# A change to a kernel

A Trainium2 kernel in Tile for eight cores. Each change is traced through the code before it is run; then its result is given, and at the end why.

## The inputs

From the reference program:

~~~python
kernel_name = 'mk_prb_d2_jaxref_r8_5742ad'
~~~

The reference program's inputs, by name, type and shape, before any split over the cores:

~~~text
L0_attn_X: bfloat16 [2, 1024, 512]
L0_attn_Wq: bfloat16 [512, 512]
L0_attn_Wk: bfloat16 [512, 128]
L0_attn_Wv: bfloat16 [512, 128]
L0_attn_Wo: bfloat16 [512, 512]
L0_ffn_W: bfloat16 [512, 512]
L0_ffn_bias: bfloat16 [512]
L0_ffn_A: bfloat16 [16, 16, 512]
L0_ffn_Bf: bfloat16 [16, 512, 16]
L0_ffn_coeffs: bfloat16 [16]
L0_ffn_scales: bfloat16 [16]
L1_attn_bv_q: bfloat16 [4, 128]
L1_attn_bv_k: bfloat16 [4, 128]
L1_attn_bv_v: bfloat16 [4, 128]
L1_ffn_router_w: bfloat16 [512, 16]
L1_ffn_router_b: bfloat16 [16]
L1_ffn_router_bias: bfloat16 [16]
L1_ffn_ew1: bfloat16 [16, 512, 128]
L1_ffn_eb1: bfloat16 [16, 128]
L1_ffn_ew2: bfloat16 [16, 512, 128]
L1_ffn_eb2: bfloat16 [16, 128]
L1_ffn_ew3: bfloat16 [16, 128, 512]
L1_ffn_eb3: bfloat16 [16, 512]
L1_ffn_sw1: bfloat16 [512, 256]
L1_ffn_sb1: bfloat16 [256]
L1_ffn_sw2: bfloat16 [512, 256]
L1_ffn_sb2: bfloat16 [256]
L1_ffn_sw3: bfloat16 [256, 512]
L1_ffn_sb3: bfloat16 [512]
~~~

## The kernel

This version passes the check below. Parts that the changes do not touch are left out, as marked.

~~~python
from contextlib import ExitStack
import ml_dtypes
import numpy as np
import concourse.bass as bass
from concourse import mybir
F32 = mybir.dt.float32
BF16 = mybir.dt.bfloat16
I32 = mybir.dt.int32
ALU = mybir.AluOpType
ACTF = mybir.ActivationFunctionType
AX = mybir.AxisListType
GROUPS = [list(range(8))]
NEG = -1.0e30
SHIFT = 300.0
def input_shard_spec():
    eight = ("core_a", "core_b", "hbm")
    return {"L0_ffn_W": (eight, None), "L0_ffn_Bf": (None, eight, None)}
def _tables():
    j = np.arange(64)
    inv = 1.0 / 10000.0 ** (np.arange(8, dtype=np.float32) / 8)
    rope = np.zeros((8, 2, 128, 32), np.float32)
    small = np.zeros((8, 2, 128, 16), np.float32)
    diag = np.zeros((8, 128, 32), np.float32)
    p = np.arange(128)
    for r in range(8):
        for g in range(2):
# ... lines 27 to 33 left out
            key = np.tile(np.arange(8), 2)
# ... lines 35 to 52 left out
    return (
        np.ascontiguousarray(rope.transpose(0, 2, 1, 3)).reshape(8, 128, 64),
        masks.astype(bf),
        ident.astype(bf),
        er,
        bones.reshape(128, 256).astype(bf),
        iota,
    )
def kernel(tc, ins, outs):
    nc = tc.nc
    out = outs[0]
    pe, dve, act, pool, sp = nc.tensor, nc.vector, nc.scalar, nc.gpsimd, nc.sync
    tabs = [nc.inline_tensor(a, name=f"tab{i}") for i, a in enumerate(_tables())]
    rope_t, mask_t, ident_t, er_t, bones_t, iota_t = tabs
    ET = mybir.EngineType
    with ExitStack() as ctx:
        cst = ctx.enter_context(tc.tile_pool(name="cst", bufs=1))
        wk = ctx.enter_context(tc.tile_pool(name="wk", bufs=2))
        pp = ctx.enter_context(tc.tile_pool(name="pp", bufs=5))
        psS = ctx.enter_context(tc.tile_pool(name="psS", bufs=2, space=bass.MemoryType.PSUM))
        psM = ctx.enter_context(tc.tile_pool(name="psM", bufs=2, space=bass.MemoryType.PSUM))
        psO = ctx.enter_context(tc.tile_pool(name="psO", bufs=1, space=bass.MemoryType.PSUM))
        psY = ctx.enter_context(tc.tile_pool(name="psY", bufs=1, space=bass.MemoryType.PSUM))
        ctx.enter_context(tc.manual_schedule(engines={ET.PE, ET.DVE, ET.Activation, ET.SP, ET.Pool}))
        pid = nc.sync.partition_id()
        def sb(shape, dt, name, tag=None, bufs=1):
            return cst.tile(shape, dt, name=name, tag=tag or name, bufs=bufs)
        early = tc.tile_pool(name="early", bufs=1)
        ea = early.__enter__()
        late = []
        def eb(shape, dt, name, tag=None, bufs=1):
            return ea.tile(shape, dt, name=name, tag=tag or name, bufs=bufs)
        def lb(shape, dt, name, tag=None, bufs=1):
            if not late:
                early.__exit__(None, None, None)
                late.append(ctx.enter_context(tc.tile_pool(name="late", bufs=1, reuse_waits="tile")))
            return late[0].tile(shape, dt, name=name, tag=tag or name, bufs=bufs)
        def mtile(shape, dt):
            return psM.tile(shape, dt, name="m", tag="m")
        heavy = []
        def load(out_ap, in_ap, depth=None):
            ins_ = sp.dma_start(out=out_ap, in_=in_ap)
            if depth:
                if len(heavy) >= depth:
                    tc.add_manual_dep(
                        ins_.ins, heavy[-depth].ins.name,
                        mybir.DependencyInfo(mybir.DependencyClass.Sync, mybir.DependencyReason.DATA), reason="queue depth")
                heavy.append(ins_)
            return ins_
        xq = [eb([128, 512], BF16, f"xq{g}") for g in range(2)]
        xr = ins["L0_attn_X"][:, :, :].rearrange("b (i r) d -> r b i d", r=8)
        ident = sb([128, 128], BF16, "ident")
        wkv = eb([128, 2, 4, 128], BF16, "wkv")
        rope = eb([128, 64], F32, "rope")
        wq = eb([128, 4, 512], BF16, "wq")
        maskb = sb([128, 64], BF16, "maskb")
        idhalf = sb([128, 128], BF16, "idhalf")
        def load_x(g):
            for b in range(2):
                sp.dma_start(
                    out=xq[g][64 * b : 64 * b + 64, :], in_=xr[bass.ds(pid, 1), b, 64 * g : 64 * g + 64, :].rearrange("o i d -> (o i) d"))
        act.dma_start(out=ident[:], in_=ident_t[:, :])
        load_x(0)
        act.dma_start(out=wkv[:, 0], in_=ins["L0_attn_Wk"][:, :].rearrange("(p k) n -> p k n", k=4))
        act.dma_start(out=wkv[:, 1], in_=ins["L0_attn_Wv"][:, :].rearrange("(p k) n -> p k n", k=4))
        load_x(1)
        sp.dma_start(out=wq[:], in_=ins["L0_attn_Wq"][:, :].rearrange("(p k) n -> p k n", k=4))
        sp.dma_start(out=rope[:], in_=rope_t[bass.ds(pid, 1), :, :].rearrange("o p f -> (o p) f"))
        sp.dma_start(out=maskb[:], in_=mask_t[bass.ds(pid, 1), :, :].rearrange("o p f -> (o p) f"))
        qs = [eb([128, 2, 4, 4, 32], BF16, f"qs{g}") for g in range(2)]
        ks = [eb([128, 8, 32], BF16, f"ks{g}") for g in range(2)]
        vp = [sb([128, 2, 4, 8, 32], BF16, f"vp{g}") for g in range(2)]
        nhalf = sb([128, 1], F32, "nhalf")
        btile = sb([1, 18, 2, 128], BF16, "btile")
        ones1 = sb([1, 128], BF16, "ones1")
        b3 = sb([32, 512], BF16, "b3")
        ones = sb([128, 1], BF16, "ones")
        gm = [sb([128, 8], F32, f"gm{g}") for g in range(2)]
        gt = [sb([128, 32], BF16, f"gt{g}") for g in range(2)]
        pool.memset(nhalf[:], -0.5)
        half = sb([128, 1], BF16, "half")
        pool.memset(half[:], 0.5)
        def clear_kq(g):
            dve.memset(ks[g][:], 0.0)
            dve.memset(ks[g][:, :, 16:17], 1.0)
            dve.memset(qs[g][:], 0.0)
        def clear_v(g, eng):
            eng.memset(vp[g][:], 0.0)
            eng.memset(vp[g][:, :, :, :, 16:17], 1.0)
        clear_kq(0)
        kz = eb([128, 2, 4, 16], BF16, "kz")
        wz = sb([128, 512], BF16, "wz")
        dve.memset(wz[:], 0.0)
        def warm(n):
            wp = psS.tile([128, 2, 512], F32, name="S", tag="S")
            for i in range(n):
                pe.matmul(wp[:, i % 2, :], wz[:, 0:128], wz[:], start=True, stop=True, skip_group_check=True)
        def dm(n, place="Y"):
            wp = (psY if place == "Y" else psO).tile([128, 512], F32, name="dm", tag=place)
            for i in range(n):
                pe.matmul(wp[:], wz[:, 0:128], wz[:], start=True, stop=True, skip_group_check=True)
        warm(14)
        dve.memset(kz[:], 0.0)
        clear_v(0, dve)
        clear_kq(1)
        pool.memset(ones[:], 1.0)
        for g in range(2):
            pool.memset(gm[g][:], -3.0e38)
            pool.memset(gt[g][:], 0.0)
            pool.memset(gt[g][:, 16:17], 1.0)
        pool.memset(ones1[:], 1.0)
        pool.memset(b3[:], 0.0)
        pool.tensor_tensor(out=idhalf[:], in0=ident[:], in1=half[:].to_broadcast([128, 128]), op=ALU.mult)
        xn = [eb([128, 512], BF16, f"xn{g}") for g in range(2)]
        xnT = [eb([128, 4, 128], BF16, f"xnT{g}") for g in range(2)]
        vown = [eb([128, 128], BF16, f"vown{g}") for g in range(2)]
        kown = [eb([128, 2, 128], BF16, f"kown{g}") for g in range(2)]
        kg = [eb([128, 8, 2, 128], BF16, f"kg{g}") for g in range(2)]
        vg = [eb([128, 8, 128], BF16, f"vg{g}") for g in range(2)]
        kr = [sb([128, 2, 2, 4, 8, 16], BF16, f"kr{g}") for g in range(2)]
        qT0 = [eb([128, 2, 4, 128], BF16, f"qT0{g}") for g in range(2)]
        qT = [sb([128, 2, 4, 128], BF16, f"qT{g}") for g in range(2)]
        cmax = [eb([128, 8, 4], F32, f"cmax{g}") for g in range(2)]
        xF = [sb([128, 512], F32, f"xF{g}") for g in range(2)]
        x1 = [sb([128, 512], F32, f"x1{g}") for g in range(2)]
        def ln_bn(x_ap, name):
            st = wk.tile([128, 6], F32, name=name + "_st")
            dve.bn_stats(out=st[:], in_=x_ap)
            return st
        def ln_rs(st, name):
            mv = wk.tile([128, 2], F32, name=name + "_mv")
            dve.bn_aggr(out=mv[:], in_=st[:])
            ve = wk.tile([128, 1], F32, name=name + "_ve")
            dve.tensor_scalar(out=ve[:], in0=mv[:, 1:2], scalar1=1e-5, scalar2=None, op0=ALU.add)
            rs = wk.tile([128, 1], F32, name=name + "_rs")
            pool.tensor_tensor(out=rs[:], in0=ve[:], in1=nhalf[:], op=ALU.pow)
            return mv, rs
        def ln_stats(x_ap, name):
            return ln_rs(ln_bn(x_ap, name), name)
        def ln_apply(x_ap, out_ap, mv, rs):
            dve.tensor_scalar(out=out_ap, in0=x_ap, scalar1=mv[:, 0:1], scalar2=rs[:], op0=ALU.subtract, op1=ALU.mult)
        def xn_transpose(g):
            tp = mtile([128, 4, 128], BF16)
            xv = xn[g][:].rearrange("p (c k) -> p k c", k=4)
            for c in range(4):
                pe.transpose(tp[:, c, :], xv[:, c, :], ident[:])
            act.copy(out=xnT[g][:], in_=tp[:])
        def do_rope(src, n, g, outs4, name, hold=None):
            cosA = rope[:, 32 * g : 32 * g + 16]
            sinA = rope[:, 32 * g + 16 : 32 * g + 32]
            t1 = ea.tile([128, n, 16], F32, name=name + "_t1", tag="rt1", bufs=2)
            t2 = ea.tile([128, n, 16], F32, name=name + "_t2", tag="rt2", bufs=2)
            s3 = src.rearrange("p (h d) -> p h d", d=16)
            dve.tensor_tensor(out=t1[:], in0=s3, in1=cosA.unsqueeze(1).to_broadcast([128, n, 16]), op=ALU.mult)
            dve.tensor_tensor(out=t2[:, :, 0:8], in0=s3[:, :, 8:16], in1=sinA[:, 0:8].unsqueeze(1).to_broadcast([128, n, 8]), op=ALU.mult)
            dve.tensor_tensor(out=t2[:, :, 8:16], in0=s3[:, :, 0:8], in1=sinA[:, 8:16].unsqueeze(1).to_broadcast([128, n, 8]), op=ALU.mult)
            if hold is not None:
                hold.append(lambda: outs4(t1, t2))
                return
            outs4(t1, t2)
        def kv_proj(g):
            kv = mtile([128, 2, 128], F32)
            for n in range(2):
                for c in range(4):
                    pe.matmul(kv[:, n, :], xnT[g][:, c, :], wkv[:, n, c, :], start=(c == 0), stop=(c == 3))
            return kv
        def k_rope(g, kv):
            def fin(t1, t2):
                dve.tensor_tensor(out=ks[g][:, :, 0:16], in0=t1[:], in1=t2[:], op=ALU.add)
            do_rope(kv[:, 0, :], 8, g, fin, "rk")
            act.copy(out=vown[g][:], in_=kv[:, 1, :])
        def k_transpose(g):
            tp = mtile([128, 2, 128], BF16)
            for h in range(2):
                pe.transpose(tp[:, h, :], ks[g][:, 4 * h : 4 * h + 4, :].rearrange("p k d -> p (k d)"), ident[:])
            act.copy(out=kown[g][:], in_=tp[:])
        def kv_gather(g):
            with tc.collective(replica_groups=GROUPS, shared_outs=[kg[g][:], vg[g][:]], sems=2) as cc:
                i1 = cc.remote_dma_broadcast_einops(
                    kg[g][:].rearrange("p r h i -> p r (h i)"), kown[g][:].rearrange("p h i -> p (h i)"),
                    remote_sem=cc.sems[0], repeat="R p f -> S p R f")
                i2 = cc.remote_dma_broadcast_einops(
                    vg[g][:], vown[g][:], remote_sem=cc.sems[1], repeat="R (k r) f -> S (R r) k f", sizes={"r": 16})
                cc.wait_inc(cc.sems[0], i1, acquire=[kg[g][:]])
                cc.wait_inc(cc.sems[1], i2, acquire=[vg[g][:]])
        def k_unpack(g, b, hs=(0, 1)):
            for h in hs:
                dve.tensor_copy(
                    out=kr[g][:, b, h].rearrange("p k r i -> p r k i"),
                    in_=kg[g][:, :, h, 64 * b : 64 * b + 64].rearrange("p r (k i) -> p r k i", k=4))
        def v_unpack(g):
            dve.tensor_copy(
                out=vp[g][:, :, :, :, 0:16].rearrange("p b k h d -> p (b k) h d"),
                in_=vg[g][:].rearrange("p k (h d) -> p k h d", d=16))
        def q_transpose(g, dst, h, eng):
            tp = mtile([128, 4, 128], BF16)
            for gg in range(4):
                pe.transpose(tp[:, gg, :], qs[g][:, h, gg, :, :].rearrange("p s d -> p (s d)"), ident[:])
            if eng is act:
                act.copy(out=dst[:, h], in_=tp[:])
            else:
                dve.tensor_copy(out=dst[:, h], in_=tp[:])
        def q_proj(g):
            qp = (psO, psY)[g].tile([128, 512], F32, name="qp", tag="OY"[g])
            for c in range(4):
                pe.matmul(qp[:], xnT[g][:, c, :], wq[:, c, :], start=(c == 0), stop=(c == 3))
            return qp
        def q_rope(g, qp, hold=None):
            def fin(t1, t2):
                for h in range(2):
                    o4 = qs[g][:, h, :, :, 0:16].rearrange("p g s d -> p s g d")
                    a4 = t1[:, 16 * h : 16 * h + 16, :].rearrange("p (s g) d -> p s g d", s=4)
                    b4 = t2[:, 16 * h : 16 * h + 16, :].rearrange("p (s g) d -> p s g d", s=4)
                    dve.tensor_tensor(out=o4, in0=a4, in1=b4, op=ALU.add)
            do_rope(qp[:], 32, g, fin, "rq", hold)
        def first_keys():
            for s in range(4):
                rows = slice(32 * s, 32 * s + 32)
                dve.tensor_copy(
                    out=kz[rows, :, s, :].rearrange("p h (b r) -> p h b r", b=2),
                    in_=kg[0][rows, :, :, :].rearrange("p r h (b i) -> p h b r i", b=2)[:, :, :, :, 0])
        def shift_scores(g):
            S = mtile([128, 8, 64], F32)
            pe.matmul(
                S[:].rearrange("p a (s k) -> p (a s) k", s=4), ident[:],
                maskb[:, 16 * g : 16 * g + 16].unsqueeze(1).to_broadcast([128, 32, 16]),
                start=True, stop=False, skip_group_check=True)
            for hg in range(8):
                pe.matmul(
                    S[:, hg, :], qT0[g][:, hg // 4, hg % 4, :], kz[:, hg // 4].rearrange("p s k -> p (s k)"),
                    start=False, stop=True, skip_group_check=True)
            return S
        def shift_write(g, h, S):
            hs = slice(4 * h, 4 * h + 4)
            dve.tensor_reduce(
                out=cmax[g][:, hs], in_=S[:, hs].rearrange("p a (s k) -> p a s k", s=4), axis=AX.X, op=ALU.max)
            dve.tensor_scalar(
                out=qs[g][:, h, :, :, 16], in0=cmax[g][:, hs], scalar1=SHIFT, scalar2=-1.0, op0=ALU.add, op1=ALU.mult)
        ws = eb([64, 512], BF16, "ws")
        load(ws[:], ins["L0_ffn_W"][:, :])
        bfs = eb([64, 16, 16], BF16, "bfs")
        load(bfs[:], ins["L0_ffn_Bf"][:, :, :].rearrange("e o r -> o e r"))
        amat = eb([128, 2, 512], BF16, "amat")
        load(amat[:], ins["L0_ffn_A"][:, :, :].rearrange("(c e) r d -> (e r) c d", c=2))
        er = eb([16, 256], F32, "er")
        load(er[:], er_t[:, :])
        cw = eb([16, 2], BF16, "cw")
        load(cw[:, 0:1], ins["L0_ffn_coeffs"][:].unsqueeze(1))
        load(cw[:, 1:2], ins["L0_ffn_scales"][:].unsqueeze(1))
        biasB = eb([128, 512], BF16, "biasB")
        load(biasB[:], ins["L0_ffn_bias"][:].partition_broadcast(128))
        wfo = eb([128, 4, 64], BF16, "wfo")
        wfg = eb([128, 8, 4, 64], BF16, "wfg")
        wer = eb([128, 2], F32, "wer")
        bft = eb([128, 2, 64], BF16, "bft")
        def ffn_a():
            wps = mtile([128, 2], F32)
            for c in range(2):
                pe.matmul(wps[:, c : c + 1], er[:, c * 128 : (c + 1) * 128], cwf[:], start=True, stop=True)
            dve.tensor_copy(out=wer[:], in_=wps[:])
        def ffn_b():
            tpb = mtile([128, 2, 64], BF16)
            for c in range(2):
                pe.transpose(tpb[:, c, :], bfs[:, 8 * c : 8 * c + 8, :].rearrange("o e r -> o (e r)"), ident[0:64, 0:64])
            for c in range(2):
                dve.tensor_scalar(out=bft[:, c, :], in0=tpb[:, c, :], scalar1=wer[:, c : c + 1], scalar2=None, op0=ALU.mult)
# ... lines 319 to 330 left out
                return
            dve.tensor_copy(out=wfo[:], in_=wf[:])
            with tc.collective(replica_groups=GROUPS, shared_outs=[wfg[:]], sems=1) as cc:
                i1 = cc.remote_dma_broadcast_einops(
                    wfg[:].rearrange("p r d o -> p r (d o)"), wfo[:].rearrange("p d o -> p (d o)"),
                    remote_sem=cc.sems[0], repeat="R p f -> S p R f")
                cc.wait_inc(cc.sems[0], i1, acquire=[wfg[:]])
        def ffn_x(g, half):
            fp = mtile([128, 256], F32)
            cs = slice(256 * half, 256 * half + 256)
            for c in range(4):
                pe.matmul(fp[:].rearrange("p (r o) -> p r o", r=4), xnT[g][:, c, :], wfg[:, 4 * half : 4 * half + 4, c, :], start=(c == 0), stop=(c == 3))
            dve.tensor_tensor(out=xF[g][:, cs], in0=fp[:], in1=xF[g][:, cs], op=ALU.add)
        bn0 = ln_bn(xq[0][:], "ln0")
        mv0, rs0 = ln_rs(bn0, "ln0")
        bn1 = ln_bn(xq[1][:], "ln0")
        ln_apply(xq[0][:], xn[0][:], mv0, rs0)
        mv1, rs1 = ln_rs(bn1, "ln0")
        xn_transpose(0)
        ln_apply(xq[1][:], xn[1][:], mv1, rs1)
        kv0 = kv_proj(0)
        k_rope(0, kv0)
        xn_transpose(1)
        qp0 = q_proj(0)
        k_transpose(0)
        kv_gather(0)
        q_rope(0, qp0)
        kv1 = kv_proj(1)
        k_rope(1, kv1)
        qp1 = q_proj(1)
        warm(2)
        q_transpose(0, qT0[0], 0, act)
        q_transpose(0, qT0[0], 1, act)
        k_transpose(1)
        warm(3)
        first_keys()
        k_unpack(0, 0, (0,))
        S0 = shift_scores(0)
        kv_gather(1)
        later = []
        q_rope(1, qp1, later)
        warm(2)
        shift_write(0, 0, S0)
        q_transpose(0, qT[0], 0, act)
        shift_write(0, 1, S0)
        q_transpose(0, qT[0], 1, act)
        later[0]()
        k_unpack(0, 0, (1,))
        v_unpack(0)
        k_unpack(0, 1)
        clear_v(1, pool)
        cwf = eb([16, 1], F32, "cwf")
        pool.tensor_tensor(out=cwf[:], in0=cw[:, 0:1], in1=cw[:, 1:2], op=ALU.mult)
        for g in range(2):
            pool.tensor_tensor(out=xF[g][:], in0=xq[g][:], in1=biasB[:], op=ALU.add)
        gate_u = eb([1, 16], BF16, "gate_u")
        sp.dma_start(out=gate_u[:], in_=kg[1][0:1, 7, 0, 0:16])
        D = 4
        wo = sb([128, 4, 512], BF16, "wo")
        load(wo[:], ins["L0_attn_Wo"][:, :].rearrange("(k p) n -> p k n", p=128), D)
        bvB = eb([128, 512], BF16, "bvB")
        load(bvB[:], ins["L1_attn_bv_v"][:, :].rearrange("h d -> (h d)").partition_broadcast(128), D)
        bvT = eb([128, 3, 4], BF16, "bvT")
        for n, nm in enumerate(("q", "k", "v")):
            load(bvT[:, n, :], ins["L1_attn_bv_" + nm][:, :].rearrange("h d -> d h"), D)
        rw = sb([128, 4, 16], BF16, "rw")
        load(rw[:], ins["L1_ffn_router_w"][:, :].rearrange("(p k) n -> p k n", k=4), D)
        rbB = sb([128, 2, 16], BF16, "rbB")
        load(rbB[:, 0, :], ins["L1_ffn_router_b"][:].partition_broadcast(128), D)
        load(rbB[:, 1, :], ins["L1_ffn_router_bias"][:].partition_broadcast(128), D)
        iota = sb([1, 16], F32, "iota")
        load(iota[:], iota_t[:, :], D)
        for n, (ebn, sbn) in enumerate((("L1_ffn_eb1", "L1_ffn_sb1"), ("L1_ffn_eb2", "L1_ffn_sb2"))):
            load(btile[:, 0:16, n, :], ins[ebn][:, :].unsqueeze(0), D)
            load(btile[:, 16:18, n, :], ins[sbn][:].rearrange("(o t i) -> o t i", o=1, t=2), D)
        load(b3[0:16, :], ins["L1_ffn_eb3"][:, :], D)
        load(b3[16:17, :], ins["L1_ffn_sb3"][:].unsqueeze(0), D)
        sw12 = sb([128, 2, 4, 256], BF16, "sw12")
        for n, nm in enumerate(("sw1", "sw2")):
            load(sw12[:, n], ins["L1_ffn_" + nm][:, :].rearrange("(p k) i -> p k i", k=4), D)
        sw3 = sb([128, 2, 512], BF16, "sw3")
        load(sw3[:], ins["L1_ffn_sw3"][:, :].rearrange("(e i) o -> i e o", e=2), D)
        w12 = sb([128, 16, 2, 4, 128], BF16, "w12")
        w3 = sb([128, 16, 512], BF16, "w3")
        for ep in range(8):
            e2 = slice(2 * ep, 2 * ep + 2)
            for n, nm in enumerate(("ew1", "ew2")):
                load(w12[:, e2, n], ins["L1_ffn_" + nm][e2, :, :].rearrange("e (p k) i -> p e k i", k=4), D)
            load(w3[:, e2, :], ins["L1_ffn_ew3"][e2, :, :].rearrange("e i o -> i e o"), D)
        al = eb([128, 3, 4], F32, "al")
        vbB = sb([128, 4, 128], BF16, "vbB")
        qk = sb([128, 4], F32, "qk")
        ab = eb([128, 12], BF16, "ab")
        onesq = eb([128, 128], BF16, "onesq")
        pool.memset(onesq[:], 1.0)
        def bind_0():
            dve.scalar_tensor_tensor(
                out=ab[:], in0=bvT[:].rearrange("p n h -> p (n h)"), scalar=-1.0, in1=bvT[:].rearrange("p n h -> p (n h)"), op0=ALU.mult, op1=ALU.max)
        def bind_a():
            ap_ = mtile([128, 12], F32)
            pe.matmul(ap_[:], onesq[:], ab[:], start=True, stop=True)
            dve.tensor_copy(out=al[:].rearrange("p n h -> p (n h)"), in_=ap_[:])
            sg = eb([128, 2, 4], F32, "sg")
            dve.tensor_scalar(out=sg[:], in0=bvT[:, 0:2, :], scalar1=0.0, scalar2=2.0, op0=ALU.is_ge, op1=ALU.mult)
            dve.tensor_scalar(out=sg[:], in0=sg[:], scalar1=-1.0, scalar2=None, op0=ALU.add)
            qk2 = eb([128, 4], F32, "qk2")
            cst_scale = float(128.0**-0.5 * 4.0 * 0.5 / (128.0 * 128.0))
            dve.tensor_tensor(out=qk[:], in0=sg[:, 0, :], in1=sg[:, 1, :], op=ALU.mult)
            dve.tensor_tensor(out=qk2[:], in0=al[:, 0, :], in1=al[:, 1, :], op=ALU.mult)
            dve.scalar_tensor_tensor(out=qk[:], in0=qk[:], scalar=cst_scale, in1=qk2[:], op0=ALU.mult, op1=ALU.mult)
        def bind_b():
            sgv = eb([128, 512], F32, "sgv")
            dve.tensor_scalar(out=sgv[:], in0=bvB[:], scalar1=0.0, scalar2=2.0, op0=ALU.is_ge, op1=ALU.mult)
            alv = eb([128, 4], F32, "alv")
            dve.tensor_scalar(out=alv[:], in0=al[:, 2, :], scalar1=0.5 / 128.0, scalar2=None, op0=ALU.mult)
            dve.scalar_tensor_tensor(
                out=vbB[:], in0=sgv[:].rearrange("p (h d) -> p h d", h=4), scalar=-1.0,
                in1=alv[:].unsqueeze(2).to_broadcast([128, 4, 128]), op0=ALU.add, op1=ALU.mult)
        mD = maskb[:, 32:48]
        m01 = maskb[:, 48:64]
        Ot = {}
        Pt = {}
        Pl = {}
        oT = {}
        def q0w(G, k):
            q0 = 16 * (k - 4 * G) if k >= 4 * G else 0
            return q0, 64 - q0
        def offsets(u):
            offs = [0]
            for b, h, k in u["items"]:
                offs.append(offs[-1] + 4 * q0w(u["G"], k)[1])
            return offs
        def unit_s(u):
            G, sp2 = u["G"], u["sp2"]
            offs = offsets(u)
            S = psS.tile([128, 2, 512], F32, name="S", tag="S")
            for n, (b, h, k) in enumerate(u["items"]):
                q0, w = q0w(G, k)
                for s2 in range(2):
                    s = 2 * sp2 + s2
                    pe.matmul(
                        S[:, s2, offs[n] : offs[n + 1]].rearrange("p (g w) -> p g w", g=4),
                        kr[k // 4][32 * s : 32 * s + 32, b, h, k % 4, :, :].rearrange("p r i -> p (r i)"),
                        qT[G][32 * s : 32 * s + 32, h, :, 64 * b + q0 : 64 * b + 64],
                        start=True, stop=True, skip_group_check=True)
            tag = "P4" if u["shared"] else "P"
            P = pp.tile([128, 2, 512], BF16, name=tag, tag=tag, bufs=2 if u["shared"] else 5)
            Pl[id(u)] = act.activation(out=P[:], in_=S[:], func=ACTF.Exp, scale=0.25)
            Pt[id(u)] = P
            n = 0
            while n < len(u["items"]):
                b, h, k = u["items"][n]
                m = n + 1
                if k >= 4 * G:
# ... lines 485 to 487 left out
                    v = P[:, :, offs[n] : offs[m]].rearrange("p s (g w) -> p s g w", w=w)[:, :, :, 0:16]
                    Pl[id(u)] = dve.tensor_tensor(out=v, in0=v, in1=mD.unsqueeze(1).unsqueeze(1).to_broadcast([128, 2, 4 * (m - n), 16]), op=ALU.min)
                n = m
        def pair_pv(pair, bsel, last=False):
            G = pair[0]["G"]
            offs = offsets(pair[0])
            O = Ot[(G, bsel)]
            first = True
            for n, (b, h, k) in enumerate(pair[0]["items"]):
# ... lines 497 to 499 left out
                for u in pair:
                    P = Pt[id(u)]
                    for s2 in range(2):
# ... lines 503 to 507 left out
                        if first:
                            tc.add_manual_dep(
                                m.ins, Pl[id(pair[-1])].ins.name,
                                mybir.DependencyInfo(mybir.DependencyClass.Sync, mybir.DependencyReason.DATA), reason="four column tiles together")
                            first = False
        def o_copy(G, b):
            if G not in oT:
                oT[G] = sb([128, 2, 4, 2, 64], BF16, f"oT{G}")
            dve.tensor_copy(out=oT[G][:, :, :, b, :], in_=Ot[(G, b)][:])
        def norm_steps(G):
            hold = {}
            def a():
                tp = mtile([128, 2, 4, 128], BF16)
                for h in range(2):
                    for g in range(4):
                        pe.transpose(tp[:, h, g, :], oT[G][:, h, g].rearrange("p b i -> p (b i)"), ident[:])
                t5 = tp[:].rearrange("p h g (s d) -> p (h g) s d", s=4)
                rd = wk.tile([128, 8, 4], F32, name="rd")
                dve.reciprocal(out=rd[:], in_=t5[:, :, :, 16])
                On = wk.tile([128, 512], BF16, name="On", bufs=1)
                for h in range(2):
                    dve.tensor_tensor(
                        out=On[:, 256 * h : 256 * h + 256].rearrange("p (s g d) -> p g s d", s=4, g=4), in0=t5[:, 4 * h : 4 * h + 4, :, 0:16],
                        in1=rd[:, 4 * h : 4 * h + 4].unsqueeze(3).to_broadcast([128, 4, 4, 16]), op=ALU.mult)
                hold["On"] = On
            def t():
                onT = wk.tile([128, 4, 128], BF16, name="onT", bufs=1)
                tq = mtile([128, 4, 128], BF16)
                for c in range(4):
                    pe.transpose(tq[:, c, :], hold["On"][:, c * 128 : (c + 1) * 128], ident[:])
                dve.tensor_copy(out=onT[:], in_=tq[:])
                hold["t"] = onT
            def p(half):
                cs = slice(256 * half, 256 * half + 256)
                px = mtile([128, 256], F32)
                for c in range(4):
                    pe.matmul(px[:], hold["t"][:, c, :], wo[:, c, cs], start=(c == 0), stop=(c == 3))
                if half == 0:
                    hold["st"] = wk.tile([128, 2, 6], F32, name="ln1_st")
                dve.tensor_tensor(out=x1[G][:, cs], in0=px[:], in1=xF[G][:, cs], op=ALU.add)
                dve.bn_stats(out=hold["st"][:, half, :], in_=x1[G][:, cs])
            return dict(a=a, t=t, p0=lambda: p(0), p1=lambda: p(1), hold=hold)
        k1r, v1g, p1h = {}, {}, []
        def layer1_steps(G):
            hd = {}
            if G == 0:
                p1h.append(lb([128, 8, 2, 4, 64], BF16, "p1"))
            p1 = p1h[0]
            def ln():
                hd["st"] = ln_rs(L[G]["hold"]["st"], "ln1")
            def ap():
                xn1 = wk.tile([128, 512], BF16, name="xn1")
                ln_apply(x1[G][:], xn1[:], *hd["st"])
                hd["xn1"] = xn1
            def trp():
                x1P = lb([128, 4, 128], BF16, f"x1P_{G}")
                tp = mtile([128, 4, 128], BF16)
                xv = hd["xn1"][:].rearrange("p (c k) -> p k c", k=4)
                for c in range(4):
                    pe.transpose(tp[:, c, :], xv[:, c, :], ident[:])
                dve.tensor_copy(out=x1P[:], in_=tp[:])
                hd["x1P"] = x1P
            def tr():
                xn1 = hd["xn1"]
                x1T = lb([128, 4, 128], BF16, f"x1T_{G}")
                tp = mtile([128, 4, 128], BF16)
                for c in range(4):
                    pe.transpose(tp[:, c, :], xn1[:, c * 128 : (c + 1) * 128], ident[:])
                act.copy(out=x1T[:], in_=tp[:])
                v1 = lb([128, 512], BF16, f"v1_{G}")
                dve.tensor_tensor(out=v1[:], in0=xn1[:], in1=vbB[:].rearrange("p h d -> p (h d)"), op=ALU.mult)
# ... lines 579 to 592 left out
            def q1_scale():
                q1T = lb([128, 4, 128], BF16, f"q1T_{G}")
                hd["q1T"] = q1T
                for h in range(4):
                    dve.tensor_scalar(out=q1T[:, h, :], in0=hd["x1T"][:, h, :], scalar1=qk[:, h : h + 1], scalar2=None, op0=ALU.mult)
            def unpack(h, eng):
                if h == 0:
                    k1r[G] = lb([128, 4, 2, 4, 8, 16], BF16, f"k1r_{G}")
                k1g = hd["k1g"]
                for b in range(2):
                    o = k1r[G][:, h, b].rearrange("p k r i -> p r k i")
                    i = k1g[:, :, h, 64 * b : 64 * b + 64].rearrange("p r (k i) -> p r k i", k=4)
                    if eng is act:
                        act.copy(out=o, in_=i)
                    else:
                        eng.tensor_copy(out=o, in_=i)
            def router_a():
                lg = mtile([128, 16], F32)
                for c in range(4):
                    pe.matmul(lg[:], hd["x1P"][:, c, :], rw[:, c, :], start=(c == 0), stop=False)
                pe.matmul(lg[:], ident[:], rbB[:, 0, :], start=False, stop=True)
                mx = wk.tile([128, 1], F32, name="mx")
                dve.tensor_reduce(out=mx[:], in_=lg[:], axis=AX.X, op=ALU.max, negate=True)
                ex = wk.tile([128, 16], F32, name="ex")
                sm = wk.tile([128, 1], F32, name="sm")
                act.activation(out=ex[:], in_=lg[:], func=ACTF.Exp, bias=mx[:], accum_out=sm[:])
                hd["ex"], hd["sm"] = ex, sm
            def router_b():
                rs = wk.tile([128, 1], F32, name="rsm")
                dve.reciprocal(out=rs[:], in_=hd["sm"][:])
                sc = wk.tile([128, 16], F32, name="sc")
                dve.scalar_tensor_tensor(out=sc[:], in0=hd["ex"][:], scalar=rs[:], in1=rbB[:, 1, :], op0=ALU.mult, op1=ALU.add)
                dve.tensor_reduce(out=gm[G][:, 0:4], in_=sc[:].rearrange("p (g e) -> p g e", g=4), axis=AX.X, op=ALU.max)
                g8 = wk.tile([128, 8], F32, name="g8")
                dve.max(out=g8[:], in_=gm[G][:])
                pen = wk.tile([128, 4], F32, name="pen")
                dve.tensor_scalar(out=pen[:], in0=gm[G][:, 0:4], scalar1=g8[:, 1:2], scalar2=NEG, op0=ALU.is_lt, op1=ALU.mult)
                mk = wk.tile([128, 16], F32, name="mk")
                dve.tensor_tensor(
                    out=mk[:].rearrange("p (g e) -> p g e", g=4), in0=sc[:].rearrange("p (g e) -> p g e", g=4),
                    in1=pen[:].unsqueeze(2).to_broadcast([128, 4, 4]), op=ALU.add)
                e8 = wk.tile([128, 8], F32, name="e8")
                dve.max(out=e8[:], in_=mk[:])
                sel = wk.tile([128, 16], BF16, name="sel")
# ... lines 637 to 639 left out
            def slots_a():
                cp = mtile([1, 16], F32)
                pe.matmul(cp[:], ones[:], hd["sel"][:], start=True, stop=True)
                key = wk.tile([1, 16], F32, name="key")
                dve.scalar_tensor_tensor(out=key[:], in0=cp[:], scalar=0.5, in1=iota[:], op0=ALU.is_gt, op1=ALU.mult)
                v8 = wk.tile([1, 8], F32, name="v8")
                dve.max(out=v8[:], in_=key[:])
                ix = sb([1, 8], mybir.dt.uint32, f"ix{G}")
                dve.max_index(out=ix[:], in_max=v8[:], in_values=key[:])
                hd["ix"], hd["key"] = ix, key
                hd["e"] = {}
            def slots_b():
                key = hd["key"]
                kn = sb([1, 16], F32, f"kn{G}")
                dve.tensor_scalar(out=kn[:], in0=key[:], scalar1=-1.0, scalar2=None, op0=ALU.mult)
                v8b = sb([1, 8], F32, f"v8b{G}")
                dve.max(out=v8b[:], in_=kn[:])
                more = sb([1, 1], I32, f"more{G}")
                dve.tensor_scalar(out=more[:], in0=v8b[:, 7:8], scalar1=-0.5, scalar2=None, op0=ALU.is_lt)
                hd["kn"], hd["v8b"], hd["more"] = kn, v8b, more
            def load_slots(base):
                ix = hd["ix"] if base == 0 else hd["ix2"]
                _, vals = nc.values_load_multi_w_load_instructions(
                    ix[0:1, :], engines=[ET.PE], min_val=0, max_val=15,
                    skip_runtime_bounds_check_because="position found by max_index in a row of 16")
                hd["e"][base] = list(vals)
            def gates(base):
                es = hd["e"][base]
                gp = mtile([128, 8], F32)
                for j in range(8):
                    pe.matmul(gp[:, j : j + 1], idhalf[:], gt[G][:, bass.ds(es[j], 1)], start=(j == 0), stop=True, skip_group_check=True)
                gs = wk.tile([128, 8], F32, name="gs", tag=f"gs{base}", bufs=1)
                dve.tensor_copy(out=gs[:], in_=gp[:])
                hd[("gs", base)] = gs
            def yinit():
                tg = mtile([32, 128], BF16)
                pe.transpose(tg[:], gt[G][:], ident[:])
                gT = wk.tile([32, 128], BF16, name="gT")
                dve.tensor_copy(out=gT[:], in_=tg[:])
                hd["gT"] = gT
            def yinit2():
                pe.matmul(hd["Y"][:], hd["gT"][:], b3[:], start=False, stop=False, skip_group_check=True)
            def moe_p(base, ep, e):
                if e == 0:
                    if G == 1 and base == 0:
                        p = psS.tile([128, 2, 512], F32, name="S", tag="S")[:, 0, :].rearrange("p (n e i) -> p n e i", e=2, n=2)
# ... lines 686 to 688 left out
                    for j in range(2):
                        if base is None:
                            pe.matmul(p[:, j], ones1[:], btile[:, 16:18, j, :], start=(j == 0), stop=False, skip_group_check=True)
                        else:
                            bt = btile[:, bass.ds(hd["e"][base][2 * ep + j], 1), :, :].rearrange("p o n i -> p (o n) i")
                            pe.matmul(p[:, :, j, :], ones1[:], bt, start=(j == 0), stop=False, skip_group_check=True)
                p = hd[("p", base, ep)]
                if base is None:
# ... lines 697 to 699 left out
                else:
                    for c in range(4):
                        rt = w12[:, bass.ds(hd["e"][base][2 * ep + e], 1), :, c, :].rearrange("p o n i -> p (o n) i")
                        pe.matmul(p[:, :, e, :], hd["x1P"][:, c, :], rt, start=False, stop=(c == 3), skip_group_check=True)
            def moe_t(base, ep):
                th = wk.tile([128, 2, 128], BF16, name="th", tag=f"moth{base or 0}", bufs=1 if base == 8 else 2)
                act.activation(out=th[:], in_=hd[("p", base, ep)][:, 0], func=ACTF.Tanh, scale=0.5)
                hd[("th", base, ep)] = th
            def moe_v(base, ep):
                p, th = hd[("p", base, ep)], hd[("th", base, ep)]
                u = wk.tile([128, 2, 128], BF16, name="u", tag=f"mou{base or 0}", bufs=1 if base == 8 else 2)
                dve.scalar_tensor_tensor(out=u[:], in0=th[:], scalar=1.0, in1=p[:, 0], op0=ALU.add, op1=ALU.mult)
                v = wk.tile([128, 2, 128], BF16, name="v", tag=f"mov{base or 0}", bufs=1 if base == 8 else 3)
# ... lines 713 to 720 left out
            def moe_h(base, ep, eng):
                tp = mtile([128, 2, 128], BF16)
                for e in range(2):
                    pe.transpose(tp[:, e, :], hd[("v", base, ep)][:, e, :], ident[:])
                hT = wk.tile([128, 2, 128], BF16, name="hT", tag=f"mohT{base or 0}", bufs=1 if base == 8 else 3)
                if eng is act:
                    act.copy(out=hT[:], in_=tp[:])
                else:
                    dve.tensor_copy(out=hT[:], in_=tp[:])
                hd[("h", base, ep)] = hT
            def moe_a(base, ep):
                moe_p(base, ep, 0)
                moe_p(base, ep, 1)
                moe_t(base, ep)
                moe_v(base, ep)
                moe_h(base, ep, dve)
            def moe_b(base, ep):
                hT = hd[("h", base, ep)]
                if base is None:
                    hd["Y"] = (psY, psO)[G].tile([128, 512], F32, name="Y", tag="YO"[G])
                for e in range(2):
                    rt = sw3[:, e, :] if base is None else w3[:, bass.ds(hd["e"][base][2 * ep + e], 1), :].rearrange("p o i -> p (o i)")
                    pe.matmul(hd["Y"][:], hT[:, e, :], rt, start=(base is None and e == 0), stop=False, skip_group_check=True)
            def more_slots():
                rv = nc.values_load(
# ... lines 746 to 769 left out
            def at_s(u):
                S = psS.tile([128, 2, 512], F32, name="S", tag="S")
# ... lines 772 to 777 left out
                T = pp.tile([128, 2, 512], BF16, name="P", tag="P")
# ... lines 779 to 786 left out
            def at_d(u):
                T = hd[("T", id(u))]
                n = 0
                while n < len(u):
                    b, k, bank, off = u[n]
                    q0, w = q0w(G, k)
                    if w == 64 and k < 4 * G:
# ... lines 794 to 796 left out
                        if (m - n) % 2 == 0 and b == 0:
                            dve.tensor_scalar(
                                out=p1[:, k : k + (m - n) // 2].rearrange("p k b h q -> p (k b h q)"),
                                in0=T[:].rearrange("p a q -> p (a q)")[:, 512 * bank + off : 512 * bank + off + 256 * (m - n)],
                                scalar1=1.0, scalar2=None, op0=ALU.add)
# ... lines 802 to 806 left out
                    src = T[:, bank, off : off + 4 * w * (m - n)].rearrange("p (h w) -> p h w", w=w)
                    dst = p1[:, k, b : b + m - n].rearrange("p b h q -> p (b h) q")
                    if k < 4 * G:
                        dve.tensor_scalar(out=dst, in0=src, scalar1=1.0, scalar2=None, op0=ALU.add)
                    else:
                        dve.scalar_tensor_tensor(
                            out=dst[:, :, q0 : q0 + 16], in0=src[:, :, 0:16], scalar=1.0,
                            in1=m01.unsqueeze(1).to_broadcast([128, 4 * (m - n), 16]), op0=ALU.add, op1=ALU.mult)
                        if w > 16:
                            dve.tensor_scalar(out=dst[:, :, q0 + 16 : 64], in0=src[:, :, 16:w], scalar1=1.0, scalar2=None, op0=ALU.add)
                    n = m
            def fin_h(half):
                cs = slice(256 * half, 256 * half + 256)
                yo = lb([128, 256], BF16, f"yoh_{half}")
                dve.tensor_tensor(out=yo[:], in0=hd["Y"][:, cs], in1=x1[G][:, cs], op=ALU.add)
                hd[("yo", half)] = yo
# ... lines 823 to 835 left out
            def at_pv(u, heads=range(4)):
                for h in heads:
                    for b, k, bank, off in u:
                        pe.matmul(
                            hd["Y"][64 * b : 64 * b + 64, h * 128 : (h + 1) * 128], p1[:, k, b, h, :],
                            v1g[k // 4][:, 4 * b + k % 4, h * 128 : (h + 1) * 128], start=False, stop=False, skip_group_check=True)
            def zero_p1():
                for kk in range(1, 4):
                    pool.memset(p1[:, kk + 4 * G, :, :, 0 : 16 * kk], 0.0)
            def fin_y():
                yo = lb([128, 512], BF16, f"yo_{G}")
                hd["yo"] = yo
                dve.tensor_tensor(out=yo[:], in0=hd["Y"][:], in1=x1[G][:], op=ALU.add)
            def fin_g():
                yo = hd["yo"]
                fg = lb([128, 8, 512], BF16, f"fg_{G}", "fg", 1)
                with tc.collective(replica_groups=GROUPS, shared_outs=[fg[:]], sems=1) as cc:
                    i1 = cc.remote_dma_broadcast_einops(fg[:], yo[:], remote_sem=cc.sems[0], repeat="R p f -> S p R f")
                    cc.wait_inc(cc.sems[0], i1, acquire=[fg[:]])
                for b in range(2):
                    sp.dma_start(
                        out=out[b, 512 * G : 512 * G + 512, :].rearrange("(i r) d -> i r d", r=8),
                        in_=fg[64 * b : 64 * b + 64, :, :])
            d = dict(ln=ln, ap=ap, tp=trp, tr=tr, rt=router_a, rb=router_b, zp=zero_p1, sl=slots_a, sn=slots_b, yi=yinit, y2=yinit2,
                     ld=lambda: load_slots(0), g=lambda: gates(0), sb=lambda: moe_b(None, 0),
                     q1=q1_scale, more=more_slots, fy=fin_y, fg=fin_g)
            for h in range(4):
                for nm, eng in (("A", act), ("D", dve), ("P", pool)):
                    d[f"k{h}{nm}"] = lambda h=h, eng=eng: unpack(h, eng)
            for nm, base, eps in (("s", None, (0,)), ("m", 0, range(4))):
                for ep in eps:
                    key = "S" if base is None else f"m{ep}"
                    d[key + "x"] = lambda base=base, ep=ep: moe_p(base, ep, 0)
                    d[key + "y"] = lambda base=base, ep=ep: (moe_p(base, ep, 1), moe_t(base, ep))
                    d[key + "v"] = lambda base=base, ep=ep: moe_v(base, ep)
                    d[key + "h"] = lambda base=base, ep=ep: moe_h(base, ep, (dve, act)[G])
                    if base is not None:
                        d[key + "b"] = lambda ep=ep: moe_b(0, ep)
            for i, u in enumerate(units1):
                d[f"s{i}"] = lambda u=u: at_s(u)
                d[f"d{i}"] = lambda u=u: at_d(u)
                d[f"v{i}"] = lambda u=u: at_pv(u)
                d[f"v{i}l"] = lambda u=u: at_pv(u, (0, 1))
                d[f"v{i}r"] = lambda u=u: at_pv(u, (2, 3))
            d["f0"] = lambda: fin_h(0)
            d["f1"] = lambda: fin_h(1)
            d["fa"] = fin_all
            d["n"] = len(units1)
            return d
        def unit(G, sp2, items, shared=False):
            return dict(G=G, sp2=sp2, items=items, shared=shared)
        plan = []
        for G in range(2):
            packs = [(0, 1, 3)] if G == 0 else [(0, 1), (2, 3), (4, 5, 7)]
            us = {b: [[unit(G, sp2, [(b, h, k) for k in pk]) for sp2 in range(2)] for h in range(2) for pk in packs] for b in range(2)}
            sh = [unit(G, sp2, [(b, h, 2 if G == 0 else 6) for b in range(2) for h in range(2)], True) for sp2 in range(2)]
            seq = [(pr, 0, None) for pr in us[0]] + [(sh, 0, "o0")] + [(pr, 1, None) for pr in us[1]]
            seq[-1] = (seq[-1][0], 1, sh)
            plan += seq
        L = {}
        def steps(G, names):
            for nm in names.split():
                if nm == "p0" and G == 0:
                    L[0].update(layer1_steps(0))
                    dve.tensor_scalar(out=sw3[:], in0=sw3[:], scalar1=0.5, scalar2=None, op0=ALU.mult)
                L[G][nm]()
        def open_layer(G):
            L[G] = dict(norm_steps(G), **layer1_steps(G))
        sh1 = []
        sh1 = []
        sh1 = []
        lo = [
            lambda: (dm(1, "O"), q_transpose(1, qT0[1], 0, dve), ffn_a()),
            lambda: (q_transpose(1, qT0[1], 1, dve), dm(1)),
            lambda: sh1.append(shift_scores(1)),
            lambda: (shift_write(1, 0, sh1[0]), shift_write(1, 1, sh1[0]), dm(2)),
            lambda: (ffn_b(), dm(2)),
            lambda: (q_transpose(1, qT[1], 0, act), dm(1)),
            lambda: (q_transpose(1, qT[1], 1, dve), ffn_c(0)),
            lambda: (ffn_c(1), k_unpack(1, 0), dm(1)),
            lambda: (dm(2), k_unpack(1, 1)),
            lambda: (dm(1), v_unpack(1), bind_0()),
        ]
        hi = ["bind dm1", "a", "X00", "t dm1", "X01", "p0", "p1 ln", "X10", "X11 ap dm1", "dm2", "tp dm1", "tr dm1", "rt zp dm1", "Sx", "Sy", "rb dm2", "Sv dm2", "sl Sh dm1", "sn yi ld dm1", "g sb m0x",
              "m0y y2", "m0v m1x", "m1y m0h q1", "m1v m0b m2x", "m2y m1h k0P k1P k2P k3P", "m1b"]
        def slot(n):
            if n < len(lo):
                if lo[n]:
                    lo[n]()
                return
            n -= len(lo)
            if n == 0:
                ab_now()
            if n < len(hi):
                steps(0, hi[n])
        def ab_now():
            L[0] = dict(norm_steps(0))
            for g in range(2):
                for half in range(2):
                    L[0][f"X{g}{half}"] = lambda g=g, half=half: ffn_x(g, half)
            L[0]["bind0"] = bind_0
            L[0]["bind"] = lambda: (bind_a(), bind_b())
            L[0]["dm1"] = lambda: dm(1)
            L[0]["dm2"] = lambda: dm(2)
        def pv_of(entry):
            pair, b, extra = entry
            G = pair[0]["G"]
            if (G, b) not in Ot:
                Ot[(G, b)] = psO.tile([128, 2, 4, 64], F32, name="O", tag="O")
            pair_pv(pair, b, last=extra is not None)
            if extra == "o0":
                o_copy(G, 0)
            elif extra is not None:
                pair_pv(extra, 1, last=True)
                o_copy(G, 1)
        k = 0
        for n in range(len(plan) + 1):
            if n == 1:
                dm(4, "O")
            if n < len(plan):
                unit_s(plan[n][0][0])
            if n:
                slot(k)
                k += 1
            if n < len(plan):
                unit_s(plan[n][0][1])
            if n:
                pv_of(plan[n - 1])
                slot(k)
                k += 1
        open_layer(1)
        while k < len(lo) + len(hi):
            slot(k)
            k += 1
        steps(0, "m2v")
        steps(1, "a")
        steps(0, "m3x m3y m2h")
        steps(1, "t")
        steps(0, "m2b s0 m3v")
        steps(1, "p0 p1")
        steps(0, "s1 m3h")
        steps(1, "ln")
        steps(0, "m3b d0")
        steps(1, "ap")
        steps(0, "d1 v0 v1")
        steps(1, "tp tr rt zp Sx Sy rb Sv")
        steps(0, "more")
        dm(2, "O")
        steps(1, "sl Sh")
        steps(0, "fy")
        steps(1, "k0P k1P k2P k3P")
        steps(0, "fg")
        steps(1, "sb yi sn q1")
        dm(2)
        steps(1, "ld g m0x m0y more m0v m1x m1y m0h m1v m2x m2y m0b m1h s0 m2v y2 m1b d0 m3x m3y m2h s1 m3v s2 m2b m3h d1 v0 s3 m3b d2 v1 d3 v2l v3l f0 v2r v3r f1 fa")
~~~

## The check

Each version is built for the chip and then run in the instruction-level simulator with its race detector on. The run must end, and the outputs must be finite and agree with the reference within bounds. A version can fail by a data race, a semaphore race, a deadlock, NaN or inf, wrong values, a read of memory that it has not written, or a refusal by the build. The simulator fills memory that was never written with NaN and refuses most reads of bytes that still belong to an earlier tile. Tile gives a tile its slot at its first write; tiles of one tag take their slots in the order in which the code first writes them, while other ready work may be reordered; a deadlock over slots is found when the kernel is built. The race detector takes semaphore waits and drains, with what follows from them, as order. Queue order serves between TensorE's matmuls and transposes, except in the row-tile case below; on another engine it does not order a compute instruction's write after an earlier compute instruction's read, whatever the distance. It also counts as data races, when nothing orders them, two engines on one PSUM bank and 32-partition quadrant, reads included; two matmuls from different row tiles of one tiling mode into one bank and quadrant; and two Pool instructions in which different Q7 cores both read or both write the same 16 partitions, the cores being counted from each operand's start partition. A wait on an engine's compute instruction covers its earlier compute instructions. Most reads of SBUF or PSUM bytes last written under another tensor's name are refused, padding included.

## Change 1, to the kernel above

~~~diff
--- before.py
+++ after.py
@@ -123,8 +123,8 @@
         ks = [eb([128, 8, 32], BF16, f"ks{g}") for g in range(2)]
         vp = [sb([128, 2, 4, 8, 32], BF16, f"vp{g}") for g in range(2)]
         nhalf = sb([128, 1], F32, "nhalf")
-        btile = sb([1, 18, 2, 128], BF16, "btile")
-        ones1 = sb([1, 128], BF16, "ones1")
+        btile = sb([128, 18, 2, 128], BF16, "btile")
+        ones1 = sb([128, 128], BF16, "ones1")
         b3 = sb([32, 512], BF16, "b3")
         ones = sb([128, 1], BF16, "ones")
         gm = [sb([128, 8], F32, f"gm{g}") for g in range(2)]
@@ -161,6 +161,7 @@
             pool.memset(gt[g][:], 0.0)
             pool.memset(gt[g][:, 16:17], 1.0)
         pool.memset(ones1[:], 1.0)
+        pool.memset(btile[:], 0.0)
         pool.memset(b3[:], 0.0)
         pool.tensor_tensor(out=idhalf[:], in0=ident[:], in1=half[:].to_broadcast([128, 128]), op=ALU.mult)
         xn = [eb([128, 512], BF16, f"xn{g}") for g in range(2)]
@@ -401,8 +402,8 @@
         iota = sb([1, 16], F32, "iota")
         load(iota[:], iota_t[:, :], D)
         for n, (ebn, sbn) in enumerate((("L1_ffn_eb1", "L1_ffn_sb1"), ("L1_ffn_eb2", "L1_ffn_sb2"))):
-            load(btile[:, 0:16, n, :], ins[ebn][:, :].unsqueeze(0), D)
-            load(btile[:, 16:18, n, :], ins[sbn][:].rearrange("(o t i) -> o t i", o=1, t=2), D)
+            load(btile[0:1, 0:16, n, :], ins[ebn][:, :].unsqueeze(0), D)
+            load(btile[0:1, 16:18, n, :], ins[sbn][:].rearrange("(o t i) -> o t i", o=1, t=2), D)
         load(b3[0:16, :], ins["L1_ffn_eb3"][:, :], D)
         load(b3[16:17, :], ins["L1_ffn_sb3"][:].unsqueeze(0), D)
         sw12 = sb([128, 2, 4, 256], BF16, "sw12")
@@ -916,8 +917,8 @@
             lambda: (dm(2), k_unpack(1, 1)),
             lambda: (dm(1), v_unpack(1), bind_0()),
         ]
-        hi = ["bind dm1", "a", "X00", "t dm1", "X01", "p0", "p1 ln", "X10", "X11 ap dm1", "dm2", "tp dm1", "tr dm1", "rt zp dm1", "Sx", "Sy", "rb dm2", "Sv dm2", "sl Sh dm1", "sn yi ld dm1", "g sb m0x",
-              "m0y y2", "m0v m1x", "m1y m0h q1", "m1v m0b m2x", "m2y m1h k0P k1P k2P k3P", "m1b"]
+        hi = ["bind dm1", "a", "X00", "t dm1", "X01", "p0", "p1 ln", "X10", "X11 ap dm1", "dm2", "tp dm1", "tr dm1", "rt zp dm1", "Sx", "Sy", "rb dm2", "Sv dm2", "sl Sh dm2", "sn yi ld dm2", "g sb m0x",
+              "m0y y2 dm1", "m0v m1x", "m1y m0h q1", "m1v m0b m2x", "m2y m1h k0P k1P k2P k3P", "m1b"]
         def slot(n):
             if n < len(lo):
                 if lo[n]:
@@ -974,14 +975,20 @@
         steps(0, "m2b s0 m3v")
         steps(1, "p0 p1")
         steps(0, "s1 m3h")
+        dm(2, "O")
         steps(1, "ln")
         steps(0, "m3b d0")
+        dm(3, "O")
         steps(1, "ap")
         steps(0, "d1 v0 v1")
-        steps(1, "tp tr rt zp Sx Sy rb Sv")
+        dm(1, "O")
+        steps(1, "tp")
+        dm(1, "O")
+        steps(1, "tr rt zp Sx Sy rb Sv")
         steps(0, "more")
+        dm(4, "O")
+        steps(1, "sl Sh")
         dm(2, "O")
-        steps(1, "sl Sh")
         steps(0, "fy")
         steps(1, "k0P k1P k2P k3P")
         steps(0, "fg")
~~~

### Trace

1. The hunks in order.
 - Hunk 1: `btile` and `ones1` grow from 1 to 128 partitions, in pool `cst`, with their own tags.
 - Hunk 2: a Pool memset of `btile` to 0.0 is added after the one of `ones1`.
 - Hunk 3: the four `btile` loads write `btile[0:1, ...]` in place of `btile[:, ...]`.
 - Hunk 4: in `hi`, `sl Sh dm1` becomes `sl Sh dm2`, `sn yi ld dm1` becomes `sn yi ld dm2`, and `m0y y2` becomes `m0y y2 dm1`. These touch tag "Y" of `psY`.
 - Hunk 5: the tail gains `dm(2, "O")`, `dm(3, "O")`, `dm(1, "O")` twice and `dm(4, "O")`; the later `dm(2, "O")` stays, now after `sl Sh`. `tp` is split from `tr rt ...`. These touch tag "O" of `psO`.

2. Hunk 1, space. `btile` holds 18·2·128 bf16 = 9216 bytes per partition and `ones1` 256 bytes. A tile of one partition already reserves its bytes on all 128, so the per-partition totals do not move.

3. Hunk 1, values. The printed bias matmuls are `pe.matmul(p[:, j], ones1[:], btile[:, 16:18, j, :], start=(j == 0), ...)` and the one with `bt = btile[:, bass.ds(hd["e"][base][2 * ep + j], 1), :, :]`. The contraction goes from K=1 to K=128. `lhsT` is [128, 128] of ones. `rhs` is [128, 1, 2, 128] flattened to [128, 256], or [128, 2, 128] for the shared expert. Does every output row still get the bias once? It does if rows 1 to 127 of `btile` are zero: the sum is 1·bias plus 127 products 1·0. The memset of hunk 2 supplies those zeros and `pool.memset(ones1[:], 1.0)` now covers all 128 rows. No NaN from unwritten rows reaches the product. The output stays at 128 partitions, and the operand starts at partition 0 on both sides.

4. Hunks 2 and 3, order. Partition 0 of `btile` is written by the Pool memset and then by the SP loads: `btile[0:1, 0:16, n, :]` and `btile[0:1, 16:18, n, :]` for n = 0, 1. Is a load able to land before the zeros? Both write the same tile, so a write-after-write dependency is tracked and a semaphore wait is put on the load. The memset stands far ahead in the code, among the early Pool work that waits on nothing heavy. Together the four loads cover 16 + 2 rows times n = 0, 1, the whole of partition 0. Source shapes are unchanged: [1, 16, 128] against [1, 16, 128]. A longer Pool memset only delays `idhalf`, whose readers wait on it.

5. Hunk 4, the first two entries. `dm` with its default does `wp = (psY if place == "Y" else psO).tile([128, 512], F32, name="dm", tag=place)`, and `psY` has `bufs=1`. Going from dm(1) to dm(2) keeps one tile and adds one matmul into it. In `sl Sh dm2` and `sn yi ld dm2`, what else holds tag "Y"? Its earlier holder is `qp1` from `q_proj(1)`, read by the three multiplies of `do_rope` in `q_rope(1, qp1, later)`, with only the final two adds held back and those reading `t1` and `t2`. Then come dummies, each finished in its own call. The slot can turn over at both places.

6. Hunk 4, the third entry: `m0y y2 dm1`. The entry before it is `g sb m0x`. There `sb=lambda: moe_b(None, 0)` runs, and with `base is None` it does `hd["Y"] = (psY, psO)[G].tile([128, 512], F32, name="Y", tag="YO"[G])`. For G = 0 that is `psY`, tag "Y", the single slot. Its first write is the matmul with `start=(base is None and e == 0)`, so layer 0's accumulator takes the slot there. Is it finished with when `dm1` comes?
 - The next entry runs `m0y`, then `y2`, which is `pe.matmul(hd["Y"][:], hd["gT"][:], b3[:], start=False, ...)`.
 - Then `dm1` asks for a second tile of tag "Y" and writes it with `pe.matmul(wp[:], wz[:, 0:128], wz[:], ...)`.
 - After it in the code, the same `hd["Y"]` is still written by `m0b` (in `m1v m0b m2x`), `m1b`, `m2b` and `m3b`, then by `v0 v1` through `at_pv`, and is read by `fin_y` in `steps(0, "fy")`.

7. What does the dummy's first write wait for? The release of `Y` depends on all its accessors, the last printed one being the VectorE add of `fin_y`. With one buffer, no second slot is free. So the dummy matmul waits on `fy`, which reads `Y` after `m0b` through `v1`, all TensorE work coded after the dummy.

8. Can TensorE pass the dummy and run `m0b` first? The kernel opens `tc.manual_schedule(engines={ET.PE, ET.DVE, ET.Activation, ET.SP, ET.Pool})`, which names TensorE, so its instructions stand in code order. The engine itself completes matmuls in program order and only pulls weight loads ahead, as the Trainium skill's TensorE page says. The dummy therefore heads the queue, waiting for matmuls behind it. A circle: dummy → release of `Y` → `fin_y` → `m0b` … `v1` → dummy. Were other work free to move past it, the dummy would merely slip to after `fy`; the manual order is what closes that way out.

9. Does the shape of the surrounding code agree? Every default `dm` in `lo` and in the original `hi` ends at `sn yi ld`, one entry before `sb`. While `Y` of layer 0 is live, the one dummy in the tail is `dm(2, "O")`; the default `dm(2)` returns only after `fy` and after layer 1's accumulator has taken tag "O". The added `dm1` is the only dummy on a tag held by a live accumulator.

10. Hunk 5, briefly. From the end of the main loop to `steps(1, "sb yi sn q1")`, tag "O" is last held by `Ot[(1, 1)]`, read by `o_copy(1, 1)` in the last `pv_of`. All the added `dm(..., "O")` calls fall between, in turn before `ln`, `ap`, `tp`, `tr`, `sl` and `fy`. Each is released when its matmuls end. Layer 1's `Y` takes tag "O" only at `sb`, after all of them. The split of `tp` keeps the order `tp tr rt ...`. No stuck slot arises here, and the accumulator of layer 0 sits in a different pool, so its bits are not cleared by these `start=True` matmuls.

11. Unseen lines: parts of `moe_p`, `moe_v`, `more_slots`, `at_s`, `fin_all` and others are left out. None can shorten the life of `hd["Y"]`, because the printed `moe_b`, `at_pv` and `fin_y` touch it after the dummy.

12. Weighing. The wider bias operands close as correct, and the tag "O" dummies close as free. The `dm1` behind `y2` asks for the only "Y" slot while layer 0's accumulator still has five kinds of access to come on or after the same in-order queue. This holds on every schedule that keeps TensorE's code order and is met when the slots are assigned, before any value exists. The forecast is a deadlock over the "Y" slot, found when the kernel is built.

Verdict before the run: it deadlocks (chance of passing: 4 in 100).

### Result

The version deadlocked.

~~~text
concourse.bass_interp.DeadlockException: Deadlock detected!
Tile dm_1299 (needed by I-1300, InstMatmult from kernel.py::153) is waiting for a slot of tag 'Y' of pool 'psY' (bufs=1); all of that tag's slots are held by Y_1275.
If the tiles on a line above must be live at the same time, raise bufs= for their tag or give some of them another tag.
Core 0, ins I-1302, InstMatmult from kernel.py::472 deadlocked waiting for instruction I-1300, InstMatmult from kernel.py::153 to start in instruction I-1302
Core 0, ins I-1303, InstMatmult from kernel.py::472 deadlocked waiting for instruction I-1302, InstMatmult from kernel.py::472 to start in instruction I-1303
Core 0, ins I-1304, InstMatmult from kernel.py::472 deadlocked waiting for instruction I-1302, InstMatmult from kernel.py::472 to start in instruction I-1304
Core 0, ins I-1307, InstActivation from kernel.py::479 deadlocked waiting for instruction I-1304, InstMatmult from kernel.py::472 to complete in instruction I-1307
Core 0, ins I-1307, InstActivation from kernel.py::479 deadlocked waiting for instruction I-1303, InstMatmult from kernel.py::472 to complete in instruction I-1307
Core 0, ins I-1307, InstActivation from kernel.py::479 deadlocked waiting for instruction I-1305, InstMatmult from /
~~~

## Trying a fix

Steps 6 to 8 found this fault: `dm_1299`, needed by I-1300, is the `dm1` behind `y2`, and `Y_1275` is layer 0's accumulator, first written in `sb`. I-1302, from line 472, queues behind the dummy. The dummy has to come before `sb`; tag "O" is no substitute, being held there by `Ot[(1, 1)]`.

~~~diff
--- before.py
+++ after.py
@@ -918,6 +918,6 @@
             lambda: (dm(1), v_unpack(1), bind_0()),
         ]
-        hi = ["bind dm1", "a", "X00", "t dm1", "X01", "p0", "p1 ln", "X10", "X11 ap dm1", "dm2", "tp dm1", "tr dm1", "rt zp dm1", "Sx", "Sy", "rb dm2", "Sv dm2", "sl Sh dm2", "sn yi ld dm2", "g sb m0x",
-              "m0y y2 dm1", "m0v m1x", "m1y m0h q1", "m1v m0b m2x", "m2y m1h k0P k1P k2P k3P", "m1b"]
+        hi = ["bind dm1", "a", "X00", "t dm1", "X01", "p0", "p1 ln", "X10", "X11 ap dm1", "dm2", "tp dm1", "tr dm1", "rt zp dm1", "Sx", "Sy", "rb dm2", "Sv dm2", "sl Sh dm2", "sn yi ld dm2", "g dm1 sb m0x",
+              "m0y y2", "m0v m1x", "m1y m0h q1", "m1v m0b m2x", "m2y m1h k0P k1P k2P k3P", "m1b"]
         def slot(n):
             if n < len(lo):
~~~

The moved dummy takes the "Y" slot after the finished dummies of `sn yi ld dm2` and gives it back before `sb` first writes the accumulator, so no TensorE instruction waits on later work. The entry count of `hi` stays 26 and no space is added. The remaining risk is a second fault hidden by the deadlock: the 128-partition `btile`, its memset before the loads, or a left-out user of tag "O". The printed lines show none, so a pass is likely. Chance of passing: 90 in 100.

The patched version passed the check.

The run confirms that the deadlock is gone and that, beside it, the wider `btile` and `ones1`, the added memset and the other dummies pass the check together; the patched version was not run on a chip. No run tested one of those hunks alone. The patch cures the fault and adds no wait on the accumulator. It gives up only the dummy's place behind `y2`; the count of dummies stays. The try is too strict in "has to come before `sb`": a place after `fy`, where the accumulator has been read for the last time, would also free the dummy from it.

## Why change 1 failed

The code gives the rule: with `bufs=1` under `tc.manual_schedule`, which names `ET.PE`, no other tile of tag "Y" may first be written by TensorE between the first and last matmul of layer 0's `hd["Y"]`; layer 1's takes tag "O". Before the change, layer 0's accumulator was protected by placement: the default dummies stood before `sb` or, in the tail, after `fy`, and the one between them used tag "O".

On a chip. The build stops while the instructions are being ordered, so no program exists and nothing reaches a chip.

The trace in hindsight. Step 6 decided it by placing the `sb` allocation one entry before `dm1`; steps 7 and 8 closed the circle. Step 9 holds as well.

Four details of other steps are false, and the verdict rests on none of them. Step 10 lists the dummy before `fy` among the added ones: five are added, before `ln`, `ap`, `tp`, `tr` and `sl`, and the one before `fy` is the old `dm(2, "O")`. Step 3 is false in "flattened to [128, 256]": `rearrange("p o n i -> p (o n) i")` gives [128, 2, 128], the same 256 columns. Step 4 is too narrow in "only delays `idhalf`": under the manual Pool order the added memset also delays the memset of `b3` and the `pow` in `ln_rs`, whose readers wait as well. Step 12 miscounts in "five kinds of access": the printed code has three kinds after the dummy, `moe_b`, `at_pv` and `fin_y`, in the seven steps `m0b`, `m1b`, `m2b`, `m3b`, `v0`, `v1` and `fy`.

The pass of the patched version agrees with what steps 3, 4, 5 and 10 concluded on the wider bias operands, the memset before the loads, the larger "Y" dummies and the added tag "O" dummies, taken together.

To carry over. When filler matmuls are added under a manual TensorE order, check that the slots of their tag are not all held by tiles whose release waits on TensorE work coded after the filler, such as an accumulator with matmuls still to come.
